# A change to a kernel

A Trainium2 kernel in raw Bass. Each change is traced through the code before it is run; then its result is given, and at the end why.

## The inputs

From the reference program:

~~~python
kernel_name = 'mk_adaln_attn_ffn_d1_seqx_r4_269f49'
~~~

The reference program's inputs, by name, type and shape:

~~~text
x: float32 [32, 64, 1024]
itok_B_0_15: int32 [32]
itok_B_1_7: int32 [32]
L0_cond_weights: float32 [16, 64, 64]
L0_attn_Wq: float32 [4096, 1024]
L0_attn_Wk: float32 [1024, 1024]
L0_attn_Wv: float32 [1024, 1024]
L0_attn_Wo: float32 [1024, 4096]
L0_attn_q_norm_w: float32 [128]
L0_attn_k_norm_w: float32 [128]
L0_cond2_weight: float32 [1024, 1024]
L0_cond2_bias: float32 [1024]
L0_cond2_lora_a_weights: float32 [8, 16, 1024]
L0_cond2_lora_b_weights: float32 [8, 1024, 16]
L0_cond2_scaling_factors: float32 [8]
L0_ffn_W_base: float32 [1024, 1024]
L0_ffn_b_base: float32 [1024]
L0_ffn_enc0: float32 [32, 1024]
L0_ffn_enc1: float32 [8, 1024]
L0_ffn_coefs0: float32 [3, 1024, 32]
L0_ffn_coefs1: float32 [3, 1024, 8]
L0_ffn_mask0: bool [3, 1024, 32]
L0_ffn_mask1: bool [3, 1024, 8]
~~~

## The kernel

This version passes the check below. Parts that the changes do not touch are left out, as marked.

~~~python
from collections import Counter
from contextlib import ExitStack
import math
import numpy as np
import concourse.bass as bass
from concourse import mybir
F32 = mybir.dt.float32
F32R = mybir.dt.float32r
I32 = mybir.dt.int32
U8 = mybir.dt.uint8
ALU = mybir.AluOpType
ACT = mybir.ActivationFunctionType
AXIS = mybir.AxisListType
P = 128
BATCH, SEQ, DM = 32, 64, 1024
KT = DM // P
HEADS, KV_HEADS, HD = 32, 8, 128
GROUP = HEADS // KV_HEADS
TOKENS = BATCH * SEQ
BLOCK = 512
TILES = BLOCK // P
BLOCKS = TOKENS // BLOCK
BPT = P // SEQ
WIDE = 512
UNIT_CHUNKS = 4
CHUNK = 1024
RAWS = 3
ADAPTERS, RANK = 8, 16
EXPERTS, ENC = 3, 40
W40 = KT * ENC
COEF = EXPERTS * W40
EPS = 1e-6
SCALING = 16.0 / 32.0
AT = dict(square=0.15, mean=1.3, scale=1.7,
# ... lines 35 to 42 left out
QUARTERS = 4
PART_OF = [(n + 2) % TILES for n in range(KT + 1)]
def units():
    out = []
    for blk in range(BLOCKS):
        for g in range(KV_HEADS):
            if g % 2 == 0:
                out.append(("kv", blk, g // 2))
            out += [("q", blk, g), ("o", blk, g)]
        out += [("f", blk, 0), ("f", blk, 1)]
    return out
class Plan:
    def __init__(self):
        self.stages, self.count, self.number = [], Counter(), {}
        self.quarter, self.side = 0, {}
        self.emptied = {}
        self.bank = {"qt": None, "s": None, "pt": None, "pv": None}
        self.mains, self.main_no, self.main_emptied = 0, {}, {}
        self.raw_of, self.raw_taken = {}, {}
        self.raws, self.raws_used = 0, RAWS + 2
        self.buffer = [None] * (RAWS + 2)
    def add(self, stage, *key):
        self.count[stage] += 1
        self.number[stage, key] = self.count[stage]
        self.stages.append((stage, key))
    def fill(self, bank, stage, key, emptied_by):
        self.emptied[stage, key] = self.bank[bank]
        self.bank[bank] = emptied_by, key
        self.add(stage, *key)
    def main(self, stage, key, emptied_by):
        self.main_no[stage, key] = self.mains
        self.main_emptied[self.mains] = emptied_by
        self.mains += 1
    def load(self, what, taken_by):
        i = self.raws % self.raws_used
        self.raws += 1
        self.raw_of[what] = i
        self.raw_taken[what] = self.buffer[i]
        self.buffer[i] = taken_by
        self.add(f"raw{i}", what)
    def later(self, delay, work):
        self.at(self.quarter, delay, work)
    def at(self, base, delay, work):
        self.side.setdefault(base + delay, []).append(work)
    def tick(self):
        self.quarter += 1
        while self.side and min(self.side) <= self.quarter:
            for work in self.side.pop(min(self.side)):
                work()
class Order(Plan):
# ... lines 93 to 101 left out
        self.norms, self.norm_no = [], {}
        self.heads, self.head_no = [], {}
# ... lines 104 to 108 left out
        self.stages_of = {}
        for stage, key in self.stages:
# ... lines 111 to 117 left out
        for stage in ("coef_masked", "coef_two", "coef_three", "coef_scaled", "coef_hi", "coef_lo"):
# ... lines 119 to 192 left out
        for stage in ("adidf", "admask", "gain_both", "gains"):
# ... lines 194 to 197 left out
        self.prepare(both=True)
        self.mix(0, 0)
        self.prepare(both=True)
        self.prepare(both=True)
        self.split_mix(0, 2)
        self.prepare(both=True)
# ... lines 204 to 208 left out
    def stationary(self, n):
        if n < 2:
            self.add(f"first{n}")
        else:
            self.load(("w2", n), ("stat_lo", (n,)))
        self.add("stat_hi", n)
        self.add("stat_lo", n)
    def weff(self, u, c):
        self.load(("base", u, c), ("weff_lo", (u, c)))
        for j in range(2):
            self.main("enc_mm", (u, c, j), ("fold", (u, c, j)))
            self.add("enc_mm", u, c, j)
            self.add("fold", u, c, j)
        self.add("weff_hi", u, c)
        self.ot_left = [("enc_mm", (u, c, 1))] * TILES
# ... lines 224 to 238 left out
    def gather(self, blk):
        for j in range(TILES * BPT):
            self.add("mixw_load", blk, j)
    def split_mix(self, blk, t):
        if t == 0:
            self.mix_before[blk] = self.mixed
            self.add("mixw_hi", blk)
            self.add("mixw_lo", blk)
        a = 2 * (t % 2)
        self.ot_before["x", blk, t] = self.ot_left[a], self.ot_left[a + 1]
        self.add("x_hi", blk, t)
        self.add("x_lo", blk, t)
    def mix(self, blk, t):
        for i, bank in enumerate(("qt", "s")):
            self.fill(bank, "mix_mm", (blk, t, i), "a_lo")
            self.bank[bank] = "a_lo", ("mix", blk, t, i)
            self.act("mix", blk, t, i)
        self.mixed = "mix_mm", (blk, t, 1)
        a = 2 * (t % 2)
        self.ot_left[a] = self.ot_left[a + 1] = self.mixed
    def act(self, of, blk, t, i):
        self.act_before[of, blk, t, i] = self.act_left[t]
        self.add("a_hi", of, blk, t, i)
        self.add("a_lo", of, blk, t, i)
    def prepare(self, both=False):
# ... lines 264 to 268 left out
        kind, blk, number = self.units[u]
# ... lines 270 to 277 left out
    def blocks(self):
        for u, (kind, blk, n) in enumerate(self.units):
            if kind == "kv":
                keys_left, values_left = self.keys_left, self.values_left
            for t in range(TILES):
# ... lines 283 to 287 left out
                if u == 0 and t in (1, 2):
                    self.mix(0, t + 1)
                if kind == "kv":
                    self.keys_before[k] = keys_left
                    self.kv_step(k, t)
                elif kind == "q":
                    self.q_step(k, n, t)
                elif kind == "o":
                    self.o_step(k, blk, n, t)
                else:
                    self.f_step(k, blk, n, t)
        while self.side:
            self.tick()
    def wide(self, k, emptied_by):
        self.main("mm", (k, 0), emptied_by)
        for c in range(QUARTERS):
            self.add("mm", k, c)
            if c < QUARTERS - 1:
                self.tick()
    def kv_step(self, k, t):
        self.wide(k, ("scale", (k,)))
        self.tick()
        base = self.quarter
        self.values_before[k] = self.values_left
        self.add("v_hi", k)
        def after_scale():
            self.add("gain", k)
            self.at(base, AT["tq"], transpose)
        def transpose():
            self.heads.append(("key_t", (k,)))
            self.fill("qt", "key_t", (k,), "k_lo")
            self.at(base, AT["tq_hi"], lambda: self.add("k_hi", k))
            self.at(base, AT["tq_lo"], lambda: self.add("k_lo", k))
        self.norm(k, lambda: self.add("v_lo", k), after_scale)
        self.head_no[k] = len(self.norms) - 1
    def norm(self, k, after_mean, after_scale):
        self.norm_no[k] = len(self.norms)
        self.norms.append(k)
        def mean():
            self.add("mean", k)
            self.add("rstd", k)
            after_mean()
        def scale():
            self.add("scale", k)
            after_scale()
        self.later(AT["square"], lambda: self.add("square", k))
        self.later(AT["mean"], mean)
        self.later(AT["scale"], scale)
    def q_step(self, k, g, t):
        self.wide(k, ("scale", (k,)))
        self.act_left[t] = "mm", (k, 3)
        self.tick()
        base = self.quarter
        def transpose():
            self.fill("qt", "query_t", (k,), "q_lo")
            self.at(base, AT["tq_hi"], q_hi)
            self.at(base, AT["tq_lo"], lambda: self.add("q_lo", k))
        def q_hi():
            self.queries_before[k] = self.queries_left
            self.add("q_hi", k)
        def scores():
            self.fill("s", "score", (k,), "biased")
            self.keys_left = self.queries_left = "score", (k,)
        def softmax():
            for stage in ("alibied", "biased", "peak", "shifted"):
                self.add(stage, k)
        def normalise():
            for stage in ("total", "inverse", "prob"):
                self.add(stage, k)
        def transpose_p():
            self.fill("pt", "prob_t", (k,), "p_lo")
            self.at(base, AT["tp_hi"], lambda: self.add("p_hi", k))
            self.at(base, AT["tp_lo"], lambda: self.add("p_lo", k))
        def values():
            self.fill("pv", "pv", (k,), "o_lo")
            self.values_left = "pv", (k,)
            self.at(base, AT["v_hi"], o_hi)
            self.at(base, AT["v_lo"], lambda: self.add("o_lo", k))
        def o_hi():
            self.ot_before[k] = self.ot_left[t]
            self.add("o_hi", k)
        def after_scale():
            for when, work in (("tq", transpose), ("s", scores), ("s_add", softmax), ("s_exp", lambda: self.add("exp", k)),
                               ("s_norm", normalise), ("tp", transpose_p), ("v", values)):
                self.at(base, AT[when], work)
        self.norm(k, lambda: None, after_scale)
    def o_step(self, k, blk, g, t):
        for i in range(2):
            self.main("mm", (k, 2 * i), ("acc", (k, i)))
            for c in range(2):
                self.add("mm", k, 2 * i + c)
                self.tick()
            self.later(AT["add"], lambda i=i: self.add("acc", k, i))
        self.ot_left[t] = "mm", (k, 3)
        if g == KV_HEADS - 1:
            self.later(AT["x1"], lambda: self.transpose_x1(k, blk, t))
            if t % 2 == 1:
                self.later(AT["low"], lambda: self.low_rank(blk, t // 2))
    def transpose_x1(self, k, blk, t):
        for i, bank in enumerate(("qt", "s")):
            self.fill(bank, "x1_t", (blk, t, i), "a_lo")
            self.bank[bank] = "a_lo", ("x1", blk, t, i)
            self.act("x1", blk, t, i)
        self.add("biased_x", blk, t)
    def low_rank(self, blk, pair):
        self.fill("pt", "low_mm", (blk, pair), "low_masked")
        self.add("low_masked", blk, pair)
        self.queries_before["low", blk, pair] = self.queries_left
        self.add("low_hi", blk, pair)
        self.add("low_lo", blk, pair)
# ... lines 398 to 402 left out
        def finish():
            self.add("acc", k, u)
            if u == 1:
                self.add(f"out{t}", blk)
# ... lines 407 to 411 left out
DMA_STAGES = ("coefs", "masks", "mixidx", "const", "mixw_load", "first", "raw", "x", "out", "f_store")
def is_dma(stage):
    return stage.rstrip("0123456789") in DMA_STAGES
class Waits:
    def __init__(self, eng, order, done):
        self.eng, self.order, self.done, self.reached = eng, order, done, {}
    def wait_ge(self, stage, *key):
        n = self.order.number[stage, key] * (16 if is_dma(stage) else 1)
        if self.reached.get(stage, 0) < n:
            self.eng.wait_ge(self.done[stage], n)
            self.reached[stage] = n
def build_program(nc, d, out):
    order = Order()
    ctx = ExitStack()
    with ctx:
        def sb(name, shape, dt=F32):
            return ctx.enter_context(nc.sbuf_tensor(name, shape, dt))
# ... lines 429 to 436 left out
        v_lo = sb("v_lo", [P, TILES, 2, HD], F32R)
# ... lines 438 to 443 left out
        score = sb("score", [P, 256])
        prob = sb("prob", [P, 256])
# ... lines 446 to 456 left out
        ident = sb("ident", [P, P])
        kgain = sb("kgain", [P, HD])
        qgain = sb("qgain", [P, HD])
        mixidx = sb("mixidx", [1, BATCH], I32)
        adidx = sb("adidx", [P, BATCH], I32)
# ... lines 462 to 469 left out
        mean = sb("mean", [P, GROUP])
        rstd = sb("rstd", [P, GROUP])
        peak = sb("peak", [P, 4])
        total = sb("total", [P, 4])
        inv = sb("inv", [P, 4])
        main_bank = [ctx.enter_context(nc.psum_tensor(f"main{i}", [P, WIDE], F32)) for i in range(3)]
        qt_bank = ctx.enter_context(nc.psum_tensor("qt_bank", [P, WIDE], F32))
        s_bank = ctx.enter_context(nc.psum_tensor("s_bank", [P, WIDE], F32))
        pt_bank = ctx.enter_context(nc.psum_tensor("pt_bank", [P, WIDE], F32))
        pv_bank = ctx.enter_context(nc.psum_tensor("pv_bank", [P, BPT, WIDE], F32))
        f_scratch = nc.dram_tensor("f_scratch", [2, UNIT_CHUNKS, P, 2, WIDE], F32).ap()
        done = {stage: ctx.enter_context(nc.semaphore(f"s_{stage}")) for stage in order.count}
# ... lines 482 to 486 left out
        enc_hi = v_hi[0:ENC, :, :, :].rearrange("p a b n -> p (a b n)")
        enc_lo = v_lo[0:ENC, :, :, :].rearrange("p a b n -> p (a b n)")
        wt_hi = ot_hi[0:ENC, :, :, :, :].rearrange("p a b c n -> p (a b c n)")[:, 0:DM]
        wt_lo = ot_lo[0:ENC, :, :, :, :].rearrange("p a b c n -> p (a b c n)")[:, 0:DM]
        even = sq[0:ENC, :]
        ones_f, ones = prob[:, 0:P], pt_hi[:, 0:P]
        low_h = qt_hi[:, :, :, :].rearrange("p b h n -> p (b h n)")
        low_l = qt_lo[:, :, :, :].rearrange("p b h n -> p (b h n)")
        act_banks = qt_bank, s_bank
        def f32(ap):
            return ap.bitcast(F32)
        def half_of(u):
            return slice(u * WIDE, (u + 1) * WIDE)
        def tile(t):
            return slice(t * P, (t + 1) * P)
        def wide(slot, kt):
            a = (kt % 2) * WIDE
            return ring_hi[:, slot, kt // 2, a:a + WIDE], ring_lo[:, slot, kt // 2, a:a + WIDE]
        weff_slot = 1, 0
        def slot_of(u):
            return (u + 3) % 2
        def unit_source(kind, n):
            return {"kv": d["wkv"], "q": d["wq"], "o": d["wo"],
                    "f": f_scratch.rearrange("u c p j n -> u c p (j n)")}[kind][n]
        def x_halves(t):
            a = 2 * (t % 2)
            return [o[:, a:a + 2, :, :, :].rearrange("p a h b n -> p (a h b n)") for o in (ot_hi, ot_lo)]
        def stage_tile(i):
            return acc[:, 2 + i // 2, (i % 2) * WIDE:(i % 2 + 1) * WIDE]
        def stationary_raw(n):
            return acc[:, 2 + n, :] if n < 2 else raw[order.raw_of["w2", n]]
        def heads_of(ap, heads):
            return ap.rearrange("p (h n) -> p h n", h=heads)
        def along(ap, heads):
            return ap.rearrange("p (h o) -> p h o", o=1).broadcast_to([P, heads, HD])
        def step(k):
            kind, blk, n = order.units[k // TILES]
            return kind, blk, n, k % TILES
        def norm_bank(k):
            return main_bank[order.main_no["mm", (k, 0)] % 3]
        def norm_width(k):
            return 2 if step(k)[0] == "kv" else GROUP
        def norm_tile(k):
            return qn[order.norm_no[k] % 2]
        def earlier_norm(k, n):
            i = order.norm_no[k] - n
            return order.norms[i] if i >= 0 else None
        def transposed(k):
            return "key_t" if step(k)[0] == "kv" else "query_t"
        def kv_of(k):
            kind, blk, g, t = step(k)
            return TILES * order.units.index(("kv", blk, g // 2)) + t
        def f_low(blk, t):
            return blk, t // 2
        def keys_out(k):
            t = k % TILES
            batches = slice(t * BPT, (t + 1) * BPT)
            return k_t[:, :, batches, 0, :], k_t[:, :, batches, 1, :]
        def act_out(t, i):
            rows = slice(4 * i, 4 * i + 4)
            return act_hi[:, rows, tile(t)], act_lo[:, rows, tile(t)]
        def ot_out(t):
            return [o[:, t, :, :, :].rearrange("p h b n -> p b h n") for o in (ot_hi, ot_lo)]
        block = ctx.enter_context(nc.Block())
        @block.sync
        def _(eng):
            w = Waits(eng, order, done)
            def load(what, src, rows=P):
                i = order.raw_of[what]
                if order.raw_taken[what] is not None:
                    stage, key = order.raw_taken[what]
                    w.wait_ge(stage, *key)
                return eng.dma_start(raw[i][0:rows, :], src).then_inc(done[f"raw{i}"], 16)
            for stage, key in order.stages:
                if stage == "mixidx":
# ... lines 562 to 565 left out
                elif stage == "mixw_load":
                    blk, j = key
                    t, b = j // BPT, j % BPT
                    w.wait_ge("mixidx")
                    w.wait_ge("mixw_zero")
                    if blk > 0:
                        w.wait_ge("mixw_lo", blk - 1)
                    which = eng.value_load(mixidx[0:1, blk * TILES * BPT + j:blk * TILES * BPT + j + 1], min_val=0, max_val=15)
                    eng.dma_start(mixw_raw[b * SEQ:(b + 1) * SEQ, t, b * SEQ:(b + 1) * SEQ],
                                  d["mix_w"][bass.ds(which, 1), :, :].rearrange("a c n -> (a c) n")).then_inc(done["mixw_load"], 16)
                elif stage.startswith("raw"):
# ... lines 577 to 585 left out
                    elif isinstance(what, tuple) and what[0] == "base":
                        load(what, d["w_base"][what[1], what[2]])
                    else:
                        u, c = divmod(what, UNIT_CHUNKS)
                        kind, blk, n = order.units[u]
# ... lines 591 to 595 left out
        def _(eng):
            w = Waits(eng, order, done)
            def products(bank, terms, start, stop):
                for n, (lh, ll, rh, rl) in enumerate(terms):
                    for m, (a, b) in enumerate(((lh, rh), (lh, rl), (ll, rh))):
                        mm = eng.matmul(bank, a, b, start=start and n == 0 and m == 0,
                                        stop=stop and n == len(terms) - 1 and m == 2)
                return mm
            def main(stage, *key):
                m = order.main_no[stage, key]
                if m >= 3:
                    emptied, of = order.main_emptied[m - 3]
                    w.wait_ge(emptied, *of)
                return main_bank[m % 3]
            def empty(stage, *key):
                if order.emptied[stage, key] is not None:
                    emptied, of = order.emptied[stage, key]
                    w.wait_ge(emptied, *of)
            def act_here(of, blk, t):
                w.wait_ge("a_hi", of, blk, t, 1)
                w.wait_ge("a_lo", of, blk, t, 1)
            def weights_here(n):
                w.wait_ge("w_hi", n)
                w.wait_ge("w_lo", n)
            for stage, key in order.stages:
# ... lines 621 to 652 left out
                elif stage == "bias_mm":
# ... lines 654 to 656 left out
                    w.wait_ge("bias_hi", u)
                    w.wait_ge("bias_lo", u)
                    eng.matmul(bank[:, :], ones, bias_parts[:, u, 0, :], start=True, stop=False)
                    eng.matmul(bank[:, :], ones, bias_parts[:, u, 1, :], start=False, stop=True).then_inc(done["bias_mm"], 1)
# ... lines 661 to 721 left out
                elif stage in ("key_t", "query_t"):
                    k, = key
                    w.wait_ge("gain" if stage == "key_t" else "scale", k)
                    empty(stage, k)
                    w.wait_ge("const", 8)
# ... lines 727 to 729 left out
                elif stage == "score":
# ... lines 731 to 737 left out
                    for hp in range(2):
                        for b in range(BPT):
# ... lines 740 to 744 left out
                            mm = eng.matmul(s_bank[:, a:a + SEQ], ll, keys[:, 0:SEQ], start=False, stop=True)
                    mm.then_inc(done["score"], 1)
                elif stage == "prob_t":
                    k, = key
                    w.wait_ge("prob", k)
                    empty("prob_t", k)
                    for hp in range(2):
                        mm = eng.transpose(pt_bank[:, tile(hp)], prob[:, tile(hp)], ident[:, :])
                    mm.then_inc(done["prob_t"], 1)
                elif stage == "pv":
                    k, = key
# ... lines 756 to 758 left out
                    w.wait_ge("v_hi", kv_of(k))
                    w.wait_ge("v_lo", kv_of(k))
                    empty("pv", k)
                    for m, (a, p) in enumerate(((v_hi, pt_hi), (v_hi, pt_lo), (v_lo, pt_hi))):
# ... lines 763 to 767 left out
        def _(eng):
            w = Waits(eng, order, done)
            def copy(dst, src, stage):
                eng.activation(dst, src, ACT.Copy).then_inc(done[stage], 1)
            def raw_here(what):
                i = order.raw_of[what]
                w.wait_ge(f"raw{i}", what)
                return raw[i]
            for stage, key in order.stages:
# ... lines 777 to 797 left out
                elif stage == "stat_hi":
# ... lines 799 to 803 left out
                    if n >= 4:
                        w.wait_ge("weff_mm", n - 4, 1, 3)
                    copy(act_hi[:, :, tile(PART_OF[n])], stationary_raw(n).rearrange("p (k n) -> p k n", k=KT), "stat_hi")
                elif stage == "even":
                    w.wait_ge("basis_mm", 1)
# ... lines 809 to 835 left out
                elif stage == "mixw_hi":
                    blk, = key
                    w.wait_ge("mixw_load", blk, TILES * BPT - 1)
                    w.wait_ge("mixw_zero")
                    if order.mix_before[blk] is not None:
                        mixed, of = order.mix_before[blk]
                        w.wait_ge(mixed, *of)
# ... lines 843 to 849 left out
                elif stage == "a_hi":
                    of, blk, t, i = key
                    w.wait_ge("mix_mm" if of == "mix" else "x1_t", blk, t, i)
                    left, by = order.act_before[of, blk, t, i]
                    w.wait_ge(left, *by)
                    copy(act_out(t, i)[0], act_banks[i][:, :].rearrange("p (k n) -> p k n", k=4), "a_hi")
                elif stage == "w_hi":
                    n, = key
                    u, c = divmod(n, UNIT_CHUNKS)
                    src = raw_here(n)
                    if u == 0:
                        w.wait_ge("weff_mm", KT, 0, c)
                    elif u == 1:
                        w.wait_ge("weff_mm", KT, 1, c)
                    else:
                        before = TILES * (u - 2) + TILES - 1
                        w.wait_ge("mm", before, 2 + c // 2 if order.units[u - 2][0] == "o" else c)
                    copy(ring_hi[:, slot_of(u), c, :], src, "w_hi")
                elif stage == "v_hi":
                    k, = key
                    w.wait_ge("mm", k, 3)
                    w.wait_ge(order.values_before[k][0], *order.values_before[k][1])
                    copy(v_hi[:, k % TILES, :, :], norm_bank(k)[:, 2 * HD:4 * HD].rearrange("p (j n) -> p j n", j=2), "v_hi")
                elif stage == "square":
                    k, = key
                    w.wait_ge("mm", k, 3)
                    if earlier_norm(k, 1) is not None:
                        w.wait_ge("mean", earlier_norm(k, 1))
                    for h in range(norm_width(k)):
                        act = eng.activation(sq[:, tile(h)], norm_bank(k)[:, tile(h)], ACT.Square, accum_out=ssum[:, h:h + 1])
                    act.then_inc(done["square"], 1)
                elif stage == "k_hi":
                    k, = key
                    w.wait_ge("key_t", k)
                    w.wait_ge(order.keys_before[k][0], *order.keys_before[k][1])
                    copy(keys_out(k)[0], qt_bank[:, 0:2 * P].rearrange("p (j b n) -> p j b n", j=2, b=BPT), "k_hi")
                elif stage == "q_hi":
                    k, = key
                    w.wait_ge("query_t", k)
                    if order.queries_before[k] is not None:
                        w.wait_ge(order.queries_before[k][0], *order.queries_before[k][1])
                    copy(qt_hi[:, :, :, :].rearrange("p b h n -> p h b n"),
                         qt_bank[:, :].rearrange("p (h b n) -> p h b n", h=GROUP, b=BPT), "q_hi")
                elif stage == "exp":
                    k, = key
                    w.wait_ge("shifted", k)
                    if order.number["prob_t", key] > 1:
                        w.wait_ge("prob_t", order.stages_of["prob_t"][order.number["prob_t", key] - 2][0])
                    else:
                        w.wait_ge("ones")
                    eng.activation(prob[:, :], score[:, :], ACT.Exp).then_inc(done["exp"], 1)
                elif stage == "p_hi":
                    k, = key
                    w.wait_ge("prob_t", k)
                    if order.number["pv", key] > 1:
                        w.wait_ge("pv", order.stages_of["pv"][order.number["pv", key] - 2][0])
                    else:
                        w.wait_ge("bias_mm", 1)
                    copy(pt_hi[:, :], pt_bank[:, 0:256], "p_hi")
                elif stage == "o_hi":
                    k, = key
                    w.wait_ge("pv", k)
                    left, of = order.ot_before[k]
                    w.wait_ge(left, *of)
                    copy(ot_out(k % TILES)[0], pv_bank[:, :, 0:256].rearrange("p b (h n) -> p b h n", h=GROUP), "o_hi")
                elif stage == "low_hi":
                    blk, pair = key
                    w.wait_ge("low_masked", blk, pair)
                    left, of = order.queries_before["low", blk, pair]
                    w.wait_ge(left, *of)
                    copy(low_h[:, slice(2 * pair * P, (2 * pair + 2) * P)], prob[:, :], "low_hi")
        @block.vector
        def _(eng):
            w = Waits(eng, order, done)
            def low(dst, src, upper, stage, *key, of=None):
                w.wait_ge(of if of else stage[:-2] + "hi", *key)
                eng.tensor_tensor(dst, src, f32(upper), ALU.subtract).then_inc(done[stage], 1)
            def add(dst, a, b, stage):
                eng.tensor_tensor(dst, a, b, ALU.add).then_inc(done[stage], 1)
            for stage, key in order.stages:
                if stage == "coef_masked":
                    w.wait_ge("coefs")
                    w.wait_ge("masks")
                    eng.tensor_tensor(coef_masked, coef_raw, mask8[:, :], ALU.mult).then_inc(done[stage], 1)
                elif stage == "coef_two":
                    w.wait_ge("coef_masked")
# ... lines 936 to 939 left out
                elif stage == "coef_scaled":
                    w.wait_ge("coef_three")
                    eng.tensor_scalar(coef_raw[:, 0:W40], coef_raw[:, W40:2 * W40], SCALING, None,
                                      ALU.mult).then_inc(done[stage], 1)
                elif stage == "coef_lo":
                    low(coef_lo, coef_raw[:, 0:W40], coef_hi, stage)
# ... lines 946 to 950 left out
                elif stage == "stat_lo":
                    n, = key
                    cols = tile(PART_OF[n])
                    low(act_lo[:, :, cols], stationary_raw(n).rearrange("p (k n) -> p k n", k=KT), act_hi[:, :, cols], stage, n)
                elif stage == "wt":
                    u, = key
                    w.wait_ge("even")
                    w.wait_ge("basis_mm", 3)
                    eng.tensor_tensor(qn[u][0:ENC, :], even, main_bank[1][0:ENC, :],
                                      (ALU.add, ALU.subtract)[u]).then_inc(done[stage], 1)
                elif stage == "wt_lo":
                    u, = key
# ... lines 963 to 977 left out
                elif stage == "bsum":
# ... lines 979 to 984 left out
                    if i == 0:
                        eng.tensor_scalar(qn[u][:, :], src, b2[:, 0:1], None, ALU.mult).then_inc(done[stage], 1)
                    else:
                        w.wait_ge("bsum", u, i - 1)
                        eng.scalar_tensor_tensor(qn[u][:, :], src, b2[:, kt:kt + 1], qn[u][:, :], ALU.mult,
                                                 ALU.add).then_inc(done[stage], 1)
                elif stage == "bias_lo":
                    u, = key
                    low(bias_parts[:, u, 1, :], qn[u][:, :], bias_parts[:, u, 0, :], stage, u)
# ... lines 994 to 1003 left out
                elif stage == "admask":
                    w.wait_ge("adidf")
                    eng.tensor_scalar(admask[:, :], adidf[:, :], adrow[:, 0:1], adscale[:, 0:1], ALU.is_equal,
                                      ALU.mult).then_inc(done[stage], 1)
                elif stage == "gain_both":
                    w.wait_ge("const", 8)
                    eng.tensor_tensor(kgain[:, :], kgain[:, :], qgain[:, :], ALU.mult).then_inc(done[stage], 1)
                elif stage == "gains":
                    w.wait_ge("gain_both")
                    eng.tensor_scalar(kgain[:, :], kgain[:, :], 1.0 / math.sqrt(HD), None, ALU.mult).then_inc(done[stage], 1)
                elif stage == "mixw_lo":
                    blk, = key
# ... lines 1016 to 1019 left out
                    low(xl, acc[:, t, :], xh, stage, blk, t)
                elif stage == "a_lo":
                    of, blk, t, i = key
                    ah, al = act_out(t, i)
                    low(al, act_banks[i][:, :].rearrange("p (k n) -> p k n", k=4), ah, stage, *key)
                elif stage == "w_lo":
                    n, = key
                    u, c = divmod(n, UNIT_CHUNKS)
                    low(ring_lo[:, slot_of(u), c, :], raw[order.raw_of[n]], ring_hi[:, slot_of(u), c, :], stage, n)
                elif stage == "mean":
                    k, = key
                    heads = norm_width(k)
                    w.wait_ge("square", k)
                    if earlier_norm(k, 1) is not None:
                        w.wait_ge("rstd", earlier_norm(k, 1))
                    eng.tensor_scalar(mean[:, 0:heads], ssum[:, 0:heads], 1.0 / HD, EPS, ALU.mult, ALU.add).then_inc(done[stage], 1)
                elif stage == "v_lo":
                    k, = key
                    w.wait_ge("square", k)
                    low(v_lo[:, k % TILES, :, :], norm_bank(k)[:, 2 * HD:4 * HD].rearrange("p (j n) -> p j n", j=2),
                        v_hi[:, k % TILES, :, :], stage, k)
                elif stage == "scale":
                    k, = key
                    heads = norm_width(k)
                    cols = slice(0, heads * HD)
                    w.wait_ge("rstd", k)
                    w.wait_ge("square", k)
                    two_back = earlier_norm(k, 2)
                    if two_back is not None:
                        w.wait_ge(transposed(two_back), two_back)
                    else:
                        w.wait_ge("bias_lo", order.norm_no[k])
                    eng.tensor_tensor(heads_of(norm_tile(k)[:, cols], heads), heads_of(norm_bank(k)[:, cols], heads),
                                      along(rstd[:, 0:heads], heads), ALU.mult).then_inc(done[stage], 1)
                elif stage == "gain":
                    k, = key
                    w.wait_ge("scale", k)
                    w.wait_ge("gains")
                    keys = heads_of(norm_tile(k)[:, 0:2 * HD], 2)
                    eng.tensor_tensor(keys, keys, kgain[:, :].rearrange("p (o n) -> p o n", o=1).broadcast_to([P, 2, HD]),
                                      ALU.mult).then_inc(done[stage], 1)
                elif stage == "k_lo":
                    k, = key
                    kh, kl = keys_out(k)
                    low(kl, qt_bank[:, 0:2 * P].rearrange("p (j b n) -> p j b n", j=2, b=BPT), kh, stage, k)
                elif stage == "q_lo":
                    k, = key
                    low(qt_lo[:, :, :, :].rearrange("p b h n -> p h b n"),
                        qt_bank[:, :].rearrange("p (h b n) -> p h b n", h=GROUP, b=BPT),
                        qt_hi[:, :, :, :].rearrange("p b h n -> p h b n"), stage, k)
                elif stage in ("alibied", "biased"):
                    k, = key
                    g = step(k)[2]
                    parts = s_bank[:, :].rearrange("p (h b c n) -> p h b c n", h=2, b=BPT, c=2)
                    rows = score[:, :].rearrange("p (h b n) -> p h b n", h=2, b=BPT)
                    if stage == "alibied":
                        w.wait_ge("score", k)
                        w.wait_ge("const", 8)
                        if order.number["exp", key] > 1:
                            w.wait_ge("exp", order.stages_of["exp"][order.number["exp", key] - 2][0])
                        table = alibi[:, 2 * g:2 * g + 2, :].rearrange("p h (o n) -> p h o n", o=1)
                        add(rows, parts[:, :, :, 0, :], table.broadcast_to([P, 2, BPT, SEQ]), stage)
                    else:
                        w.wait_ge("alibied", k)
                        add(rows, parts[:, :, :, 1, :], rows, stage)
                elif stage == "peak":
                    k, = key
                    w.wait_ge("biased", k)
                    eng.tensor_reduce(peak[:, :], score[:, :].rearrange("p (r n) -> p r n", n=SEQ), AXIS.X,
                                      ALU.max).then_inc(done[stage], 1)
                elif stage == "shifted":
                    k, = key
                    w.wait_ge("peak", k)
                    by_row = score[:, :].rearrange("p (r n) -> p r n", n=SEQ)
                    eng.tensor_tensor(by_row, by_row, peak[:, :].rearrange("p (r o) -> p r o", o=1).broadcast_to([P, 4, SEQ]),
                                      ALU.subtract).then_inc(done[stage], 1)
                elif stage == "total":
                    k, = key
                    w.wait_ge("exp", k)
                    eng.tensor_reduce(total[:, :], prob[:, :].rearrange("p (r n) -> p r n", n=SEQ), AXIS.X,
                                      ALU.add).then_inc(done[stage], 1)
                elif stage == "inverse":
                    k, = key
                    w.wait_ge("total", k)
                    eng.reciprocal(inv[:, :], total[:, :]).then_inc(done[stage], 1)
                elif stage == "prob":
                    k, = key
                    w.wait_ge("inverse", k)
                    by_row = prob[:, :].rearrange("p (r n) -> p r n", n=SEQ)
                    eng.tensor_tensor(by_row, by_row, inv[:, :].rearrange("p (r o) -> p r o", o=1).broadcast_to([P, 4, SEQ]),
                                      ALU.mult).then_inc(done[stage], 1)
                elif stage == "p_lo":
                    k, = key
                    low(pt_lo[:, :], pt_bank[:, 0:256], pt_hi[:, :], stage, k)
                elif stage == "o_lo":
                    k, = key
                    oh, ol = ot_out(k % TILES)
                    low(ol, pv_bank[:, :, 0:256].rearrange("p b (h n) -> p b h n", h=GROUP), oh, stage, k)
                elif stage == "acc":
                    k, i = key
                    kind, blk, n, t = step(k)
                    if kind == "f":
                        w.wait_ge("mm", k, 3)
                        w.wait_ge("biased_x", blk, t)
                        bank = norm_bank(k)
                    else:
                        w.wait_ge("mm", k, 2 * i + 1)
                        w.wait_ge(f"x{t}", blk)
                        bank = main_bank[order.main_no["mm", (k, 2 * i)] % 3]
                    add(acc[:, t, half_of(i)], bank[:, :], acc[:, t, half_of(i)], stage)
                elif stage == "low_masked":
                    blk, pair = key
                    w.wait_ge("low_mm", blk, pair)
                    before = [k for k, in order.stages_of["prob_t"] if k < TILES * order.units.index(("f", blk, 0))]
                    w.wait_ge("prob_t", before[-1])
                    if order.number[stage, key] > 1:
                        w.wait_ge("low_lo", *order.stages_of["low_lo"][order.number[stage, key] - 2])
                    n_batch = 2 * BPT
                    first = blk * TILES * BPT + pair * n_batch
                    chosen = admask[:, first:first + n_batch].rearrange("p (b o) -> p b o", o=1).broadcast_to([P, n_batch, SEQ])
                    w.wait_ge("admask")
                    eng.tensor_tensor(prob[:, :].rearrange("p (b n) -> p b n", b=n_batch),
                                      pt_bank[:, 0:2 * P].rearrange("p (b n) -> p b n", b=n_batch), chosen,
                                      ALU.mult).then_inc(done[stage], 1)
                elif stage == "low_lo":
                    blk, pair = key
                    cols = slice(2 * pair * P, (2 * pair + 2) * P)
                    low(low_l[:, cols], prob[:, :], low_h[:, cols], stage, blk, pair)
        @block.gpsimd
        def _(eng):
            w = Waits(eng, order, done)
            for stage, key in order.stages:
# ... lines 1152 to 1161 left out
                elif stage in ("x0", "x1", "x2", "x3"):
# ... lines 1163 to 1166 left out
                    elif t < 2:
                        left, of = order.first_tiles[t]
                        w.wait_ge(left, *of)
                    else:
                        for left, of in order.stage_left:
                            w.wait_ge(left, *of)
                    eng.dma_start(acc[:, t, :], d["x"][blk * TILES + t]).then_inc(done[stage], 16)
                elif stage == "rstd":
                    k, = key
                    heads = norm_width(k)
                    w.wait_ge("mean", k)
                    w.wait_ge("half_set")
                    if earlier_norm(k, 1) is not None:
                        w.wait_ge("scale", earlier_norm(k, 1))
                    eng.tensor_tensor(rstd[:, 0:heads], mean[:, 0:heads], half[:, 0:heads], ALU.pow).then_inc(done[stage], 1)
                elif stage == "biased_x":
                    blk, t = key
# ... lines 1184 to 1197 left out
def _wide_units(w, n_units):
    return w.reshape(UNIT_CHUNKS, 2, P, n_units, WIDE).transpose(3, 0, 2, 1, 4).reshape(
        n_units, UNIT_CHUNKS, P, CHUNK)
def _by_parity():
    frequency = (np.arange(DM) + 1) // 2
    return np.concatenate([np.flatnonzero(frequency % 2 == 0), np.flatnonzero(frequency % 2 == 1)])
def _basis():
    n = DM
    at = np.arange(n // 2)
    rows = np.zeros((n, n // 2))
    rows[0] = math.sqrt(n) / n
    f = np.arange(1, (n - 1) // 2 + 1)
    angle = 2 * math.pi * ((f[:, None] * at[None, :]) % n) / n
    rows[1:n - 1:2] = math.sqrt(n / 2.0) * 2 / n * np.cos(angle)
    rows[2:n:2] = math.sqrt(n / 2.0) * 2 / n * np.sin(angle)
    rows[n - 1] = math.sqrt(n) / n * np.where(at % 2 == 0, 1.0, -1.0)
    return rows.astype(np.float32)
def _alibi():
    start = 2 ** (-2 ** (-(math.log2(HEADS) - 3)))
    slopes = np.array([start * start ** i for i in range(HEADS)], dtype=np.float32)
    pos = np.arange(SEQ, dtype=np.float32)
    rel = pos[None, :] - pos[:, None]
    table = np.where(rel > 0, np.float32(-1e30), slopes[:, None, None] * rel).astype(np.float32)
    return table.reshape(HEADS // 2, 2, SEQ, SEQ).transpose(1, 2, 0, 3).reshape(P, HEADS // 2, SEQ)
def kernel(x, itok_B_0_15, itok_B_1_7, L0_cond_weights, L0_attn_Wq, L0_attn_Wk, L0_attn_Wv, L0_attn_Wo,
           L0_attn_q_norm_w, L0_attn_k_norm_w, L0_cond2_weight, L0_cond2_bias, L0_cond2_lora_a_weights,
           L0_cond2_lora_b_weights, L0_cond2_scaling_factors, L0_ffn_W_base, L0_ffn_b_base, L0_ffn_enc0,
           L0_ffn_enc1, L0_ffn_coefs0, L0_ffn_coefs1, L0_ffn_mask0, L0_ffn_mask1):
    import concourse.bacc as bacc
    from concourse.bass_utils import run_bass_kernel_spmd
    A = np.asarray
    wk = A(L0_attn_Wk).reshape(4, 2 * HD, DM)
    wv = A(L0_attn_Wv).reshape(4, 2 * HD, DM)
    wkv = np.concatenate([wk, wv], axis=1).reshape(4 * WIDE, DM)
    coefs = np.concatenate([A(L0_ffn_coefs0), A(L0_ffn_coefs1)], axis=2)
    masks = np.concatenate([A(L0_ffn_mask0), A(L0_ffn_mask1)], axis=2)
    def by_row(a):
        return a[:, _by_parity()].reshape(EXPERTS, KT, P, ENC).transpose(2, 0, 1, 3).reshape(P, EXPERTS * KT * ENC)
    w2 = A(L0_cond2_weight).reshape(KT, P, KT, P).transpose(2, 1, 0, 3).reshape(KT, P, CHUNK)
    lora_b = A(L0_cond2_lora_b_weights).transpose(1, 0, 2).reshape(KT, P, P).transpose(1, 0, 2).reshape(1, P, CHUNK)
    host = {
        "x": A(x).reshape(TOKENS // P, P, DM),
        "mix_of_batch": A(itok_B_0_15).reshape(1, BATCH),
        "adapter_of_batch": np.broadcast_to(A(itok_B_1_7).reshape(1, BATCH), (P, BATCH)),
        "adapter_of_row": (np.arange(P) // RANK).astype(np.float32).reshape(P, 1),
        "adapter_scale": np.repeat(A(L0_cond2_scaling_factors), RANK).reshape(P, 1),
        "mix_w": A(L0_cond_weights),
        "wq": _wide_units(A(L0_attn_Wq).T, KV_HEADS),
        "wkv": _wide_units(wkv.T, 4),
        "wo": A(L0_attn_Wo).T.reshape(KV_HEADS, GROUP, HD, DM),
        "q_norm_w": np.broadcast_to(A(L0_attn_q_norm_w), (P, HD)),
        "k_norm_w": np.broadcast_to(A(L0_attn_k_norm_w), (P, HD)),
        "w2_units": np.concatenate([w2, lora_b], axis=0),
        "b2": A(L0_cond2_bias).reshape(KT, P).T,
        "lora_a": A(L0_cond2_lora_a_weights).reshape(P, KT, P).transpose(2, 1, 0).reshape(P, CHUNK),
        "w_base": _wide_units(A(L0_ffn_W_base).T, 2),
        "b_base": np.broadcast_to(A(L0_ffn_b_base), (P, DM)),
        "encoders": np.concatenate([A(L0_ffn_enc0), A(L0_ffn_enc1)], axis=0),
        "coefs": by_row(coefs),
        "masks": by_row(masks),
        "basis": _wide_units(_basis()[_by_parity()], 1),
        "alibi": _alibi(),
        "identity": np.eye(P, dtype=np.float32),
    }
    nc = bacc.Bacc("TRN2", target_bir_lowering=False, num_devices=1)
    arrays, aps = {}, {}
    for name, a in host.items():
        a = np.ascontiguousarray(a)
        arrays[f"in_{name}"] = a
        aps[name] = nc.dram_tensor(f"in_{name}", a.shape, mybir.dt.from_np(a.dtype), kind="ExternalInput").ap()
    out = nc.dram_tensor("out_tokens", (TOKENS // P, P, DM), F32, kind="ExternalOutput").ap()
    build_program(nc, aps, out)
    r = run_bass_kernel_spmd(nc, [arrays], core_ids=[0])
    return r.results[0]["out_tokens"].reshape(BATCH, SEQ, DM)
~~~

## The check

Each version is built for the chip and then run in the instruction-level simulator with its race detector on. The run must end, and the outputs must be finite and agree with the reference within bounds. A version can fail by a data race, a semaphore race, a deadlock, NaN or inf, wrong values, a read of memory that it has not written, or a refusal by the build. The simulator fills memory that was never written with NaN and refuses most reads of bytes that still belong to an earlier tile. The race detector takes semaphore waits and drains, with what follows from them, as order. Queue order serves between TensorE's matmuls and transposes, except in the row-tile case below; on another engine it does not order a compute instruction's write after an earlier compute instruction's read, whatever the distance. It also counts as data races, when nothing orders them, two engines on one PSUM bank and 32-partition quadrant, reads included; two matmuls from different row tiles of one tiling mode into one bank and quadrant; and two Pool instructions in which different Q7 cores both read or both write the same 16 partitions, the cores being counted from each operand's start partition. A wait on an engine's compute instruction covers its earlier compute instructions. Most reads of SBUF or PSUM bytes last written under another tensor's name are refused, padding included.

## Change 1, to the kernel above

~~~diff
--- before.py
+++ after.py
@@ -349,10 +349,10 @@
             self.fill("s", "score", (k,), "biased")
             self.keys_left = self.queries_left = "score", (k,)
         def softmax():
-            for stage in ("alibied", "biased", "peak", "shifted"):
+            for stage in ("alibied", "biased", "peak"):
                 self.add(stage, k)
         def normalise():
-            for stage in ("total", "inverse", "prob"):
+            for stage in ("inverse", "prob"):
                 self.add(stage, k)
         def transpose_p():
             self.fill("pt", "prob_t", (k,), "p_lo")
@@ -517,8 +517,6 @@
             return acc[:, 2 + n, :] if n < 2 else raw[order.raw_of["w2", n]]
         def heads_of(ap, heads):
             return ap.rearrange("p (h n) -> p h n", h=heads)
-        def along(ap, heads):
-            return ap.rearrange("p (h o) -> p h o", o=1).broadcast_to([P, heads, HD])
         def step(k):
             kind, blk, n = order.units[k // TILES]
             return kind, blk, n, k % TILES
@@ -870,6 +868,21 @@
                     w.wait_ge("mm", k, 3)
                     w.wait_ge(order.values_before[k][0], *order.values_before[k][1])
                     copy(v_hi[:, k % TILES, :, :], norm_bank(k)[:, 2 * HD:4 * HD].rearrange("p (j n) -> p j n", j=2), "v_hi")
+                elif stage == "scale":
+                    k, = key
+                    heads = norm_width(k)
+                    cols = slice(0, heads * HD)
+                    w.wait_ge("rstd", k)
+                    if step(k)[0] == "kv":
+                        w.wait_ge("v_lo", k)
+                    two_back = earlier_norm(k, 2)
+                    if two_back is not None:
+                        w.wait_ge(transposed(two_back), two_back)
+                    else:
+                        w.wait_ge("bias_lo", order.norm_no[k])
+                    for h in range(heads):
+                        act = eng.activation(norm_tile(k)[:, tile(h)], norm_bank(k)[:, tile(h)], ACT.Copy, scale=rstd[:, h:h + 1])
+                    act.then_inc(done[stage], 1)
                 elif stage == "square":
                     k, = key
                     w.wait_ge("mm", k, 3)
@@ -892,12 +905,18 @@
                          qt_bank[:, :].rearrange("p (h b n) -> p h b n", h=GROUP, b=BPT), "q_hi")
                 elif stage == "exp":
                     k, = key
-                    w.wait_ge("shifted", k)
+                    w.wait_ge("peak", k)
                     if order.number["prob_t", key] > 1:
-                        w.wait_ge("prob_t", order.stages_of["prob_t"][order.number["prob_t", key] - 2][0])
+                        before = order.stages_of["prob_t"][order.number["prob_t", key] - 2][0]
+                        w.wait_ge("prob_t", before)
+                        w.wait_ge("inverse", before)
                     else:
                         w.wait_ge("ones")
-                    eng.activation(prob[:, :], score[:, :], ACT.Exp).then_inc(done["exp"], 1)
+                    for r in range(4):
+                        cols = slice(r * SEQ, (r + 1) * SEQ)
+                        act = eng.activation(prob[:, cols], score[:, cols], ACT.Exp, bias=peak[:, r:r + 1], scale=-1.0,
+                                             accum_out=total[:, r:r + 1])
+                    act.then_inc(done["exp"], 1)
                 elif stage == "p_hi":
                     k, = key
                     w.wait_ge("prob_t", k)
@@ -1038,19 +1057,6 @@
                     w.wait_ge("square", k)
                     low(v_lo[:, k % TILES, :, :], norm_bank(k)[:, 2 * HD:4 * HD].rearrange("p (j n) -> p j n", j=2),
                         v_hi[:, k % TILES, :, :], stage, k)
-                elif stage == "scale":
-                    k, = key
-                    heads = norm_width(k)
-                    cols = slice(0, heads * HD)
-                    w.wait_ge("rstd", k)
-                    w.wait_ge("square", k)
-                    two_back = earlier_norm(k, 2)
-                    if two_back is not None:
-                        w.wait_ge(transposed(two_back), two_back)
-                    else:
-                        w.wait_ge("bias_lo", order.norm_no[k])
-                    eng.tensor_tensor(heads_of(norm_tile(k)[:, cols], heads), heads_of(norm_bank(k)[:, cols], heads),
-                                      along(rstd[:, 0:heads], heads), ALU.mult).then_inc(done[stage], 1)
                 elif stage == "gain":
                     k, = key
                     w.wait_ge("scale", k)
@@ -1078,29 +1084,19 @@
                         if order.number["exp", key] > 1:
                             w.wait_ge("exp", order.stages_of["exp"][order.number["exp", key] - 2][0])
                         table = alibi[:, 2 * g:2 * g + 2, :].rearrange("p h (o n) -> p h o n", o=1)
-                        add(rows, parts[:, :, :, 0, :], table.broadcast_to([P, 2, BPT, SEQ]), stage)
+                        eng.tensor_tensor(rows, table.broadcast_to([P, 2, BPT, SEQ]), parts[:, :, :, 0, :],
+                                          ALU.subtract).then_inc(done[stage], 1)
                     else:
                         w.wait_ge("alibied", k)
-                        add(rows, parts[:, :, :, 1, :], rows, stage)
+                        eng.tensor_tensor(rows, rows, parts[:, :, :, 1, :], ALU.subtract).then_inc(done[stage], 1)
                 elif stage == "peak":
                     k, = key
                     w.wait_ge("biased", k)
                     eng.tensor_reduce(peak[:, :], score[:, :].rearrange("p (r n) -> p r n", n=SEQ), AXIS.X,
-                                      ALU.max).then_inc(done[stage], 1)
-                elif stage == "shifted":
-                    k, = key
-                    w.wait_ge("peak", k)
-                    by_row = score[:, :].rearrange("p (r n) -> p r n", n=SEQ)
-                    eng.tensor_tensor(by_row, by_row, peak[:, :].rearrange("p (r o) -> p r o", o=1).broadcast_to([P, 4, SEQ]),
-                                      ALU.subtract).then_inc(done[stage], 1)
-                elif stage == "total":
+                                      ALU.min).then_inc(done[stage], 1)
+                elif stage == "inverse":
                     k, = key
                     w.wait_ge("exp", k)
-                    eng.tensor_reduce(total[:, :], prob[:, :].rearrange("p (r n) -> p r n", n=SEQ), AXIS.X,
-                                      ALU.add).then_inc(done[stage], 1)
-                elif stage == "inverse":
-                    k, = key
-                    w.wait_ge("total", k)
                     eng.reciprocal(inv[:, :], total[:, :]).then_inc(done[stage], 1)
                 elif stage == "prob":
                     k, = key
@@ -1218,7 +1214,7 @@
     pos = np.arange(SEQ, dtype=np.float32)
     rel = pos[None, :] - pos[:, None]
     table = np.where(rel > 0, np.float32(-1e30), slopes[:, None, None] * rel).astype(np.float32)
-    return table.reshape(HEADS // 2, 2, SEQ, SEQ).transpose(1, 2, 0, 3).reshape(P, HEADS // 2, SEQ)
+    return -table.reshape(HEADS // 2, 2, SEQ, SEQ).transpose(1, 2, 0, 3).reshape(P, HEADS // 2, SEQ)
 def kernel(x, itok_B_0_15, itok_B_1_7, L0_cond_weights, L0_attn_Wq, L0_attn_Wk, L0_attn_Wv, L0_attn_Wo,
            L0_attn_q_norm_w, L0_attn_k_norm_w, L0_cond2_weight, L0_cond2_bias, L0_cond2_lora_a_weights,
            L0_cond2_lora_b_weights, L0_cond2_scaling_factors, L0_ffn_W_base, L0_ffn_b_base, L0_ffn_enc0,
~~~

### Trace

**1. Hunks in order.**
- a. `softmax`/`normalise` drop the stages `shifted` and `total`, and with them two semaphores.
- b. Helper `along` is removed.
- c. `scale` is added on ScalarE: one Copy per head from `norm_bank(k)` (PSUM `main_bank`) to `qn`, with `scale=rstd[:, h:h + 1]`.
- d. `exp` waits on `peak` and `inverse`(before), and becomes four activations with `bias=peak`, `scale=-1.0`, `accum_out=total`.
- e. VectorE `scale` is removed.
- f. `alibied` and `biased` become subtracts, `peak` becomes `min`, the `shifted` and `total` blocks go, and `inverse` waits on `exp`.
- g. `_alibi` returns the negated table.

**2. Signs (d, f, g).** Call the original table T: slope·rel for rel ≤ 0, and −1e30 for rel > 0. Call the two PSUM parts S0 and S1.
- Before the change: score = S0 + T + S1, prob = exp(score − max).
- After g, `alibi` holds −T.
- `alibied` computes `table − parts0` = −T − S0, and `biased` computes `rows − parts1` = −T − S0 − S1 = −score.
- `peak` = min(−score) = −max(score).
- The Trainium skill, "ScalarE: Activation LUTs", gives out = func(scale·in + bias). So exp(−1·(−score) − max) = exp(score − max).
- A masked element holds +1e30, so it never wins the min, and exp(−1e30 + bias) is 0. The diagonal element is unmasked, so each total is at least 1.

The question is whether the negation is applied twice. It is applied once in the table, the subtracts keep it, and `scale=-1.0` undoes it. The signs agree.

**3. Shapes (d).** `score` is [128, 256] and `peak` reduces `p (r n)` with n = 64, giving 4 columns. The trips are r=0 cols 0:64, r=1 cols 64:128, r=2 cols 128:192, r=3 cols 192:256, each paired with `peak[:, r]` and `total[:, r]`. This is the grouping the removed `by_row` used. `bias` is a [128,1] fp32 SBUF pointer, a form that page lists. Each `total` column is written once per step, before `inverse` reads it. Whether `accum_out` starts from zero in each instruction, the Trainium skill does not say. `square` writes `ssum[:, h]` through `accum_out` on every step with no printed clear, and `mean` depends on the fresh value, so the kernel's code supports a fresh sum.

**4. Names (b, e).** `along` was used in the printed code only by the removed `scale`. `heads_of` stays for `gain`. `cols` in the new `scale` is unused and harmless. `order.number["shifted"]` and `order.number["total"]` are referenced nowhere printed.

**5. Waits removed with `shifted` and `total`.** Write k' for the previous q step.
- *`peak` read, then overwritten.* The reader is now ScalarE `exp`(k'), and the next writer is VectorE `peak`(k). The chain is `peak`(k) → `w.wait_ge("biased", k)` → `alibied`(k), which has `w.wait_ge("exp", ...)` on k'. The increment sits on the fourth activation, and a wait on a compute instruction covers that engine's earlier compute instructions. Closed.
- *`score` read by `exp`(k).* It waits on `peak`(k), which follows `biased`(k). The overwrite by `alibied` of the next step waits on `exp`(k).
- *`total`.* It is written by `exp`(k) and read by `inverse`(k) behind `w.wait_ge("exp", k)`. The next write is behind `w.wait_ge("inverse", before)`. On the first q step there is no earlier reader.
- *`inv`.* `inverse`(k) follows `exp`(k), which follows `prob_t`(k'), `prob`(k') and so the earlier read of `inv`.
- *`prob` in place.* `prob`(k) → `inverse`(k) → `exp`(k), so the chain reaches the write.
- *`prob` shared with `low_masked`/`low_hi`/`low_lo`.* `exp`(k) used to follow `shifted`(k), which followed `peak`(k). It now follows `peak`(k). Both are VectorE instructions added together in `softmax`, with nothing between them, so the earlier VectorE work covered is the same.

Could the new `inverse` wait deadlock? `prob_t`(before) already depends on `inverse`(before), so it adds no new edge.

**6. New `scale`: operands and data (c).** For a kv step `heads` = 2, so cols 0:128 and 128:256. For a q step `heads` = 4, so cols 0:512. `rstd[:, h]` is written by GpSimd `rstd`(k), with `w.wait_ge("rstd", k)`. The PSUM data is covered by `rstd` → `mean` → `square` → `mm`(k, 3). That chain also replaces the dropped `wait_ge("square", k)`. A PSUM source with an fp32 SBUF destination is legal for ScalarE. The special Copy handling concerns function id 128. The Trainium skill, "ScalarE activation tables: per-element evaluation and per-set limits", says Copy gets special operand handling in the back end without giving the rule, and it lists scale as an immediate or a per-partition pointer. No printed line shows a refusal; a small doubt stays on this operand.

**7. New `scale`: bank sharing.** In a kv step, `v_lo` on VectorE reads cols 256:512 of the same bank that `scale` reads at cols 0:256. This is one bank and the same quadrants, so it counts as a race if unordered. The line `w.wait_ge("v_lo", k)` orders it. Is `v_lo` issued earlier? It is added in `mean()` at base+1.3, and `scale` at base+1.7. `v_lo` waits on `square` and `v_hi`, and both precede `scale` on ScalarE, so there is no cycle. In a q step `after_mean` is empty and only ScalarE reads the bank.

**8. Bank release.** `self.wide(k, ("scale", (k,)))` frees the bank on `scale`. Previously `v_lo` was covered as an earlier VectorE instruction. Now it is covered through the explicit wait, and `v_hi` and `square` are earlier ScalarE instructions. TensorE's `main` wait three banks later therefore follows every reader.

**9. `qn` write after read.** Slots alternate by `norm_no % 2`.
- For norms 0 and 1, `w.wait_ge("bias_lo", 0)` and `("bias_lo", 1)` cover the VectorE read of `qn[u]` and the earlier VectorE uses `bsum` and `wt`. `low` waits on `bias_hi`, so that read is covered too.
- From norm 2 on, the wait is on `key_t` or `query_t` of two back. `key_t` follows `gain`, which modifies `qn` in place.
- Readers: `gain` and `query_t` wait on `scale`(k). `rstd` of the next norm waits on `scale` before overwriting `rstd`.

All these waits go by stage name, and `done["scale"]` is now incremented once per step, by ScalarE alone. The count stays equal to `order.number`.

**10. Coverage lost by moving `scale` off VectorE.** A wait on `scale`(k) used to cover earlier VectorE work.
- *`mean` buffer.* `mean`(k+1) waits on `rstd`(k) directly.
- *`ssum`.* `square`(k+1) waits on `mean`(k) directly.
- *`qt_bank`.* `query_t` and `key_t` use `empty(...)` on `q_lo`, `k_lo` or `a_lo`.
- *`act_hi`, `v_hi`, `k_t`.* These are ordered by `mm`, `pv` and `score` waits, which do not pass through `scale`.
- *`mix_mm` after `x_lo`.* These lines are left out and are not guessed at.

No printed pair loses its order.

**11. Deadlock.** Every engine walks `order.stages` in one global order. `scale` keeps its place in that list and its waits. The new waits (`v_lo`(k), `peak`(k), `inverse`(before), `exp`(k)) all point at stages added earlier in the list. A cycle cannot form from them. Parts of `__init__`, `blocks`, `f_step`, `prepare`, `product` and the setup are left out.

**12. Weighing.** The arithmetic equals the original softmax, every removed wait has a replacement, and space does not grow. The riskiest new access is the ScalarE read of the kv bank beside VectorE's `v_lo`, closed by `w.wait_ge("v_lo", k)`. The remaining doubt is the pointer `scale` on a Copy at build time. The forecast is a pass.

Verdict before the run: it passes the check (chance of passing: 80 in 100).

### Result

The version passed the check.

## Why change 1 passed

A near version failed with a data race:

~~~text
PsumBankConflict: PSUM bank conflict (core 0): Activation READ(main2) and the earlier DVE READ(main2) both use PSUM bank 2, partitions 0-31, and nothing orders them: the earlier instruction is DVE instruction #111 and engine Activation is only synchronized with DVE instructions through #110.
Prior Instruction I-21651 : DVE TensorTensor wait:S[s_v_hi]>=1 out=[dt.float32r@v_lo_set:[[1024, 128], [1, 256]]] in=[dt.float32@main2_set+256:[[512, 128], [1, 256]], dt.float32@v_hi_set:[[1024, 128], [1, 256]]] op=AluOpType.subtract  update:S[s_v_lo]++1
[cut]
~~~

From that version to this one:

~~~diff
--- before.py
+++ after.py
@@ -874,5 +874,6 @@
                     cols = slice(0, heads * HD)
                     w.wait_ge("rstd", k)
-                    w.wait_ge("square", k)
+                    if step(k)[0] == "kv":
+                        w.wait_ge("v_lo", k)
                     two_back = earlier_norm(k, 2)
                     if two_back is not None:
~~~

Moving `scale` from VectorE to ScalarE adds a ScalarE read of the kv step's `main_bank` after `v_hi` and `square`, the only ScalarE reads that `v_lo` waits on. ScalarE's `scale` reads cols 0:256 while VectorE's `v_lo` reads cols 256:512 of the same bank, on the same partitions. The check counts two engines on one bank and quadrant as a race, reads included. The Trainium skill, "PSUM — Partial Sum Buffer", reports the collision as measured on trn2 for a ScalarE read against a VectorE read, even on disjoint columns.

In the original kernel both reads ran on VectorE, and `w.wait_ge("square", k)` kept them behind ScalarE's reads of the bank. The near version carried that wait over and had none on `v_lo`. On ScalarE it names the engine's own earlier instruction and orders nothing against VectorE.

The message matches this. The prior instruction waits on `s_v_hi`, reads `main2_set+256`, writes `v_lo_set` and updates `s_v_lo`, so it is `v_lo`. ScalarE was synchronized only through #110, likely `mean` by way of `rstd`, one short of #111. The message is cut before the later instruction. `v_lo` already waits on `v_hi` and `square`, ScalarE's other printed reads of the bank in a kv step, and the only lines that differ are in `scale`, so the later read is the new `scale`.

`if step(k)[0] == "kv": w.wait_ge("v_lo", k)` orders the pair. It also makes the bank release on `scale` cover `v_lo`. In q steps `after_mean` is empty, so the wait is not needed there. The chip was not run.

The trace in hindsight. Step 7 decided it: it found the bank shared by `scale` and `v_lo` and closed it with `w.wait_ge("v_lo", k)`. Step 11 is false in saying that `scale` keeps its waits: it drops `w.wait_ge("square", k)`, which step 6 had found replaced by the chain through `rstd`. Step 7's order rests on printed lines: `v_hi` is added at once, and 0.15, 1.3 and 1.7 are printed. Step 11's order of `peak`, `exp` and `inverse` rests on `AT` entries that are left out. Step 10 left `mix_mm` open. The pass settles, for the build and the simulator, that a Copy accepts a pointer `scale` (steps 6, 12) and that `accum_out` gives fresh totals (step 3). It settles neither on the chip.

To carry over. When a read of a PSUM bank moves from VectorE to ScalarE, list every VectorE access left on that bank, even at other columns, and check that a wait, direct or through other engines, orders the two. A carried-over wait on a stage of the new engine no longer does so.
